# A change to a kernel

A Trainium2 kernel in raw Bass. Each change is traced through the code before it is run; then its result is given, and at the end why.

## The inputs

The reference program's inputs, by name, type and shape:

~~~text
x: float32 [32, 256, 256]
ctx_512: float32 [32, 77, 128]
L0_attn_W_theta: float32 [64, 256]
L0_attn_W_phi: float32 [64, 256]
L0_attn_W_g: float32 [256, 256]
L0_xattn_Wq: float32 [256, 1024]
L0_xattn_Wk: float32 [128, 1024]
L0_xattn_Wv: float32 [128, 1024]
L0_xattn_Wo: float32 [1024, 256]
L0_xattn_bo: float32 [256]
L0_ffn_router_indices: int32 [512, 2]
L0_ffn_routing_weights: float32 [512, 8]
L0_ffn_gate_up_proj: float32 [8, 256, 512]
L0_ffn_gate_up_proj_bias: float32 [8, 512]
L0_ffn_down_proj: float32 [8, 256, 256]
L0_ffn_down_proj_bias: float32 [8, 256]
L1_attn_Wq: float32 [256, 256]
L1_attn_Wk: float32 [256, 256]
L1_attn_Wv: float32 [256, 256]
L1_attn_Wg: float32 [256, 256]
L1_attn_Wgt: float32 [256, 16]
L1_attn_Wo: float32 [256, 256]
L1_xattn_Wq: float32 [256, 256]
L1_xattn_bq: float32 [256]
L1_xattn_Wk: float32 [128, 256]
L1_xattn_bk: float32 [256]
L1_xattn_Wv: float32 [128, 256]
L1_xattn_bv: float32 [256]
L1_ffn_gate_weight: float32 [8, 256]
L1_ffn_ln_gamma: float32 [256]
L1_ffn_ln_beta: float32 [256]
L1_ffn_wi: float32 [8, 256, 1024]
L1_ffn_wo: float32 [8, 1024, 256]
L1_ffn_conf_w1: float32 [128, 256]
L1_ffn_conf_b1: float32 [128]
L1_ffn_conf_w2: float32 [1, 128]
L1_ffn_conf_b2: float32 [1]
L1_ffn_comp_w: float32 [1, 256]
L1_ffn_comp_b: float32 [1]
~~~

## The kernel

This version passes the check below. Parts that the changes do not touch are left out, as marked.

~~~python
from contextlib import ExitStack
import concourse.bass as bass
from concourse import mybir
ALU = mybir.AluOpType
ACT = mybir.ActivationFunctionType
AX = mybir.AxisListType
F32 = mybir.dt.float32
BF16 = mybir.dt.bfloat16
I32 = mybir.dt.int32
P = 128
B, T, D = 32, 256, 256
NT = T // P
KD = D // P
LATENT = 64
def linear_attention(nc, res, ident, x_in, wthT, wphT, wgT, prefetch):
    L2 = 2 * LATENT
    with ExitStack() as ctx:
        def sb(name, shape, dt=F32):
            return ctx.enter_context(nc.sbuf_tensor("A_" + name, shape, dt))
        def psum(name, shape):
            return ctx.enter_context(nc.psum_tensor("A_" + name, shape, F32))
        def sem(name):
            return ctx.enter_context(nc.semaphore("A_" + name))
# ... lines 24 to 26 left out
        xT = sb("xT", [P, KD, T])
        tp = sb("tp", [P, 2, NT, L2])
        thetaT = sb("thetaT", [LATENT, T])
        u = sb("u", [P, KD, LATENT])
        v = sb("v", [LATENT, D])
        ps_xT = psum("ps_xT", [P, KD, T])
        ps_tp = psum("ps_tp", [P, NT, L2])
        ps_tT = psum("ps_tT", [L2, T])
# ... lines 35 to 37 left out
        weights, x_loaded, xn_ready, xT_done, xT_ready, tp_done, tp_ready = map(
            sem, "weights x_loaded xn_ready xT_done xT_ready tp_done tp_ready".split())
        tT_done, tT_ready, u_done, u_ready, v_done, v_ready, out_done, out_added = map(
            sem, "tT_done tT_ready u_done u_ready v_done v_ready out_done out_added".split())
# ... lines 42 to 172 left out
def cross_attention_weights(nc, ctx, inner):
    shapes = {"wqT": [P, inner // P, D], "wk": [P, inner], "wv": [P, inner], "wo": [P, inner // P, D], "bo": [P, D]}
    w = {k: ctx.enter_context(nc.sbuf_tensor("B_" + k, shape, F32)) for k, shape in shapes.items()}
    return w, ctx.enter_context(nc.semaphore("B_w_loaded"))
# ... lines 177 to 182 left out
def cross_attention(nc, res, ident, half, eps, ctxT, ctx_loaded, w, w_loaded):
    H, HD, S = 16, 64, ctxT.shape[2]
    INNER = H * HD
    MT = INNER // P
    Q = 4
    HQ = H // Q
    KB = 3
    G = 32
    U = T // (2 * G)
# ... lines 192 to 194 left out
    with ExitStack() as ctx:
        def sb(name, shape, dt=F32):
            return ctx.enter_context(nc.sbuf_tensor("B_" + name, shape, dt))
        def psum(name, shape):
            return ctx.enter_context(nc.psum_tensor("B_" + name, shape, F32))
# ... lines 200 to 205 left out
        xT = sb("xT", [P, 2, KD, T])
# ... lines 207 to 209 left out
        xk = sb("xk", [P, 2, KD, H, S])
# ... lines 211 to 213 left out
        rsum = sb("rsum", [P, U, 2 * HQ])
        rinv = sb("rinv", [P, U, 2 * HQ])
        pT = sb("pT", [P, KB, HQ, T])
        oT = sb("oT", [P, MT, T])
        ps_s = [psum(f"ps_s{i}", [P, 2, 512]) for i in range(2)]
        ps_m = psum("ps_m", [P, 4, 512])
        def sem(name):
            return ctx.enter_context(nc.semaphore("B_" + name))
        stats, stats_seen, aggr, var_eps, rstd_ready, xn_ready, resid_ready, ctxk_ready, ctxv_ready, pads_ready, seen = map(
            sem, "stats stats_seen aggr var_eps rstd_ready xn_ready resid_ready ctxk_ready ctxv_ready pads_ready seen".split())
        s_done, av_done, xk_done, k_done, v_done, xT_done, w_done = map(
            sem, "s_done av_done xk_done k_done v_done xT_done w_done".split())
        exp_ready, pT_ready, oT_ready, xk_ready, k_ready, v_ready, xT_ready = map(
            sem, "exp_ready pT_ready oT_ready xk_ready k_ready v_ready xT_ready".split())
        max_ready, sub_ready, sum_ready, inv_ready, prob_ready, res_ready = map(
            sem, "max_ready sub_ready sum_ready inv_ready prob_ready res_ready".split())
# ... lines 230 to 269 left out
        def _(pe):
            def transpose_x(b, bank):
                pe.wait_ge(xn_ready, b + 1)
                for k in range(KD):
                    for t in range(NT):
                        last = nc.tensor.transpose(ps_m[:, bank, k * T + t * P:k * T + (t + 1) * P],
# ... lines 276 to 312 left out
            def values(b, par):
                pe.wait_ge(pT_ready, b * U + U)
                pe.wait_ge(v_ready, b * 2 + 2)
                for r in range(2):
                    for kb in range(KB):
                        for q in range(Q):
                            rows = slice(q * G, (q + 1) * G)
                            for c in range(2):
                                last = nc.tensor.matmul(ps_m[c * HD:(c + 1) * HD, q, r * T:(r + 1) * T], v[rows, par, kb, 2 * r + c],
# ... lines 322 to 331 left out
            def even(b, j, prev, more):
                nb = b + 1
                pe.wait_ge(sub_ready, b * U + 1)
# ... lines 335 to 337 left out
                pe.wait_ge(sub_ready, b * U + 2)
# ... lines 339 to 352 left out
                pe.wait_ge(sub_ready, b * U + 3)
                scores(0, 1)
                pe.wait_ge(sub_ready, b * U + 4)
# ... lines 356 to 360 left out
            def odd(b, j, more):
                nb = b + 1
                pe.wait_ge(sub_ready, b * U + 1)
                scores(2, 1)
                project_out(b - 1, 0, 0)
                pe.wait_ge(sub_ready, b * U + 2)
# ... lines 367 to 370 left out
                if more:
# ... lines 372 to 384 left out
                    pe.wait_ge(sub_ready, b * U + 3)
                    pe.wait_ge(xk_ready, j * NA + 12)
                    scores(0, 0)
                    pe.wait_ge(sub_ready, b * U + 4)
# ... lines 389 to 418 left out
        def _(act):
            def exponential(b, u):
                p = prob[:, u % 2].rearrange("p g h k -> p (g h) k")[:, :, 0:S]
                act.wait_ge(sub_ready, b * U + u + 1)
# ... lines 423 to 446 left out
            def copy_oT(b):
                act.wait_ge(av_done, b + 1)
                for r in range(2):
                    nc.scalar.activation(oT[:, 4 * r:4 * r + 4], ps_m[:, :, r * T:(r + 1) * T], ACT.Copy).then_inc(oT_ready, 1)
# ... lines 451 to 498 left out
        def _(dve):
# ... lines 500 to 516 left out
            def shift(b, u):
                sc = ps_s[u % 2][:, :, 0:HQ * S].rearrange("p g (h k) -> p g h k", k=S)
                m = mx[:, u % 2].rearrange("p (g h) -> p g h", g=2)
                dve.wait_ge(s_done, b * U + u + 1)
                nc.vector.tensor_reduce(m, sc, AX.X, ALU.max).then_inc(max_ready, 1)
                dve.wait_ge(max_ready, b * U + u + 1)
                nc.vector.tensor_tensor(prob[:, u % 2, :, :, 0:S], sc, m.unsqueeze(3).to_broadcast([P, 2, HQ, S]),
                                        ALU.subtract).then_inc(sub_ready, 1)
            def normalise(b, u, first=False):
                p = prob[:, u % 2].rearrange("p g h k -> p (g h) k")[:, :, 0:S]
                dve.wait_ge(exp_ready, b * U + u + 1)
                nc.vector.tensor_reduce(rsum[:, u], p, AX.X, ALU.add).then_inc(sum_ready, 1)
                dve.wait_ge(sum_ready, b * U + u + 1)
                nc.vector.reciprocal(rinv[:, u], rsum[:, u]).then_inc(inv_ready, 1)
                dve.wait_ge(inv_ready, b * U + u + 1)
                nc.vector.tensor_tensor(p, p, rinv[:, u].unsqueeze(2).to_broadcast([P, 2 * HQ, S]), ALU.mult).then_inc(prob_ready, 1)
                dve.wait_ge(prob_ready, b * U + u + 1)
# ... lines 534 to 574 left out
def expert_ffn(nc, res, ident, half, idx_d, rw_d, wgu_d, bgu_d, wdn_d, bdn_d, prefetch):
    E, NTOK = wgu_d.shape[0], idx_d.shape[0]
    TI = NTOK // P
    NB = NTOK // T
    with ExitStack() as ctx:
        def sb(name, shape, dt=F32):
            return ctx.enter_context(nc.sbuf_tensor("C_" + name, shape, dt))
        def psum(name, shape):
            return ctx.enter_context(nc.psum_tensor("C_" + name, shape, F32))
# ... lines 584 to 607 left out
        def sem(name):
            return ctx.enter_context(nc.semaphore("C_" + name))
        in_loaded, gu_loaded0, gu_loaded1, dn_loaded0, dn_loaded1, step, stats, aggr, var_eps, rstd_ready, xn_ready = map(
            sem, "in_loaded gu_loaded0 gu_loaded1 dn_loaded0 dn_loaded1 step stats aggr var_eps rstd_ready xn_ready".split())
        xT_done, xT_ready, coef_ready, cT_done, cT_ready, bias_done, acc_init = map(
            sem, "xT_done xT_ready coef_ready cT_done cT_ready bias_done acc_init".split())
        h_done, h_read, sig_ready, inter_step, inter_ready, d_done, d_read = map(
            sem, "h_done h_read sig_ready inter_step inter_ready d_done d_read".split())
# ... lines 616 to 776 left out
RET_H, RET_D = 16, 16
RET_U = 4
# ... lines 779 to 789 left out
def retention_weights(nc, ctx):
    shapes = {"wqk": [P, KD, 2 * D], "wvg": [P, KD, 2 * D], "wgt": [P, KD, RET_H], "wo": [P, KD, D], "upto": [P, P],
              "after": [P, P], "head_mask": [P, 2], "block_mask": [P, P], "pick": [P, RET_H, T]}
    w = {k: ctx.enter_context(nc.sbuf_tensor("D_" + k, shape, BF16 if k == "pick" else F32)) for k, shape in shapes.items()}
    return w, ctx.enter_context(nc.semaphore("D_w_loaded"))
def load_retention_weights(sp, w, w_loaded, i):
    for name in ("wqk", "wvg", "wgt", "wo"):
        sp.dma_start(w[name][:], i["L1_attn_" + name].rearrange("(k p) n -> p k n", p=P)).then_inc(w_loaded, 16)
    for name in ("upto", "after", "head_mask", "block_mask", "pick"):
        sp.dma_start(w[name][:], i[name]).then_inc(w_loaded, 16)
def gated_retention(nc, res, ident, half, eps, w, w_loaded, prefetch):
    H, HD, U = RET_H, RET_D, RET_U
    HT = H // 2
    with ExitStack() as ctx:
        def sb(name, shape, dt=F32):
            return ctx.enter_context(nc.sbuf_tensor("D_" + name, shape, dt))
        def psum(name, shape):
            return ctx.enter_context(nc.psum_tensor("D_" + name, shape, F32))
        wqk, wvg, wgt, wo, upto, after, head_mask, block_mask, pick = (w[k] for k in (
            "wqk", "wvg", "wgt", "wo",
            "upto",
            "after",
            "head_mask",
            "block_mask",
            "pick"))
        st = sb("st", [P, NT, 6])
        mv = sb("mv", [P, NT, 2])
        veps = sb("veps", [P, NT])
        r1 = sb("r1", [P, NT])
        r1sq = sb("r1sq", [P, NT])
        var1 = sb("var1", [P, NT])
        var1_eps = sb("var1_eps", [P, NT])
        r2 = sb("r2", [P, NT])
        rstd = sb("rstd", [P, NT])
        xn = sb("xn", [P, NT, D])
        xT = sb("xT", [P, KD, T])
        qk = sb("qk", [P, NT, 2, D])
        v_raw = sb("v_raw", [P, NT, D])
        g_raw = sb("g_raw", [P, NT, D])
        v = sb("v", [P, NT, H // 2, 3, HD])
        sq = sb("sq", [P, 3, NT, D])
        ssq = sb("ssq", [P, 3, NT])
        msq = sb("msq", [P, 3, NT])
        half6 = sb("half6", [P, 3, NT])
        half32 = sb("half32", [P, NT, H])
        rms = sb("rms", [P, 3, NT])
        za = sb("za", [P, NT, H])
        zm = sb("zm", [P, NT, H])
        ze = sb("ze", [P, NT, H])
        zl = sb("zl", [P, NT, H])
# ... lines 840 to 846 stand in the diff
        kd = sb("kd", [P, D])
        qdT = sb("qdT", [P, 2, P])
        state = sb("state", [P, 2, P])
        dexp = sb("dexp", [P, 2, HT * P])
        att = sb("att", [P, 2, HT, P])
        oT = sb("oT", [P, 2, T])
        o_raw = sb("o_raw", [P, NT, D])
        osq = sb("osq", [P, NT, H, HD])
        oss = sb("oss", [P, NT, H])
        oms = sb("oms", [P, NT, H])
        orms = sb("orms", [P, NT, H])
        eg = sb("eg", [P, NT, D])
        sg = sb("sg", [P, NT, D])
        y = sb("y", [P, NT, D])
        yT = sb("yT", [P, KD, T])
        ps_e = psum("ps_e", [P, 2, 512])
        ps_s = psum("ps_s", [P, 2, 512])
        ps_f = [psum(f"ps_f{i}", [P, 512]) for i in range(2)]
        ps_c = psum("ps_c", [P, 512])
        ps_oT = psum("ps_oT", [P, 2, T])
        c_bc, c_bcT, c_z = ps_c[:, 0:2 * H], ps_c[:, 64:64 + T], ps_c[:, 384:384 + NT * H]
        def sem(name):
            return ctx.enter_context(nc.semaphore("D_" + name))
        set_ready, stats, seen, aggr, var_eps, rstd_ready, xn_ready, resid_ready = map(
            sem, "set_ready stats seen aggr var_eps rstd_ready xn_ready resid_ready".split())
        xT_done, qk_done, vg_done, z_done, bc_done, bcT_done, qkT_done, qdT_done = map(
            sem, "xT_done qk_done vg_done z_done bc_done bcT_done qkT_done qdT_done".split())
        e_done, s_done, st_done, av_done, o_done, yT_done, w_done = map(
            sem, "e_done s_done st_done av_done o_done yT_done w_done".split())
        xT_ready, qk_raw, vg_raw, ssq_ready, ze_ready, zl_ready, dec_ready, qkT_ready, qdT_ready = map(
            sem, "xT_ready qk_raw vg_raw ssq_ready ze_ready zl_ready dec_ready qkT_ready qdT_ready".split())
        exp_ready, oT_ready, osq_ready, o_ready, eg_ready, yT_ready, norm_step = map(
# ... lines 879 to 885 stand in the diff
        block = ctx.enter_context(nc.Block())
        def steps(engine, body):
            body(0, prev=False, nxt=True, nxt2=True)
            with engine.Fori(1, B - 2) as b:
                body(b, prev=True, nxt=True, nxt2=True)
            body(B - 2, prev=True, nxt=True, nxt2=False)
            body(B - 1, prev=True, nxt=False, nxt2=False)
# ... lines 893 to 904 stand in the diff
        @block.gpsimd
        def _(pool):
            def norm_scale(b, double):
                pool.wait_ge(aggr, b + 1)
                nc.gpsimd.tensor_tensor(veps[:], mv[:, :, 1], eps[:], ALU.add).then_inc(var_eps, 1)
                pool.wait_ge(var_eps, b + 1)
                if not double:
                    nc.gpsimd.tensor_tensor(rstd[:], veps[:], half[:], ALU.pow).then_inc(rstd_ready, 1)
                    return
                n = (b - 2) * 5
                nc.gpsimd.tensor_tensor(r1[:], veps[:], half[:], ALU.pow).then_inc(norm_step, 1)
                pool.wait_ge(norm_step, n + 1)
                nc.gpsimd.tensor_tensor(r1sq[:], r1[:], r1[:], ALU.mult).then_inc(norm_step, 1)
                pool.wait_ge(norm_step, n + 2)
                nc.gpsimd.tensor_tensor(var1[:], r1sq[:], mv[:, :, 1], ALU.mult).then_inc(norm_step, 1)
                pool.wait_ge(norm_step, n + 3)
                nc.gpsimd.tensor_tensor(var1_eps[:], var1[:], eps[:], ALU.add).then_inc(norm_step, 1)
                pool.wait_ge(norm_step, n + 4)
                nc.gpsimd.tensor_tensor(r2[:], var1_eps[:], half[:], ALU.pow).then_inc(norm_step, 1)
                pool.wait_ge(norm_step, n + 5)
                nc.gpsimd.tensor_tensor(rstd[:], r1[:], r2[:], ALU.mult).then_inc(rstd_ready, 1)
            def keep_residual(b):
                pool.wait_ge(xn_ready, b + 1)
                nc.gpsimd.tensor_copy(res[:, b], xn[:]).then_inc(resid_ready, 1)
            def qkv_scale(b):
                pool.wait_ge(ssq_ready, b * 6 + 6)
                pool.sem_inc(seen)
                nc.gpsimd.tensor_scalar(msq[:], ssq[:], 1.0 / D, 1e-6, ALU.mult, ALU.add).then_inc(msq_ready, 1)
                pool.wait_ge(msq_ready, b + 1)
                nc.gpsimd.tensor_tensor(rms[:], msq[:], half6[:], ALU.pow).then_inc(rms_ready, 1)
            def decayed(b):
                pool.wait_ge(qk_ready, b + 1)
                pool.wait_ge(dec_ready, b + 1)
                for dst, c, w, n in ((qd, 1, 0, 0), (kd, 0, 1, 1)):
                    last = nc.gpsimd.tensor_tensor(dst[:].rearrange("p (h d) -> p h d", d=HD),
                                                   qk[:, c, w].rearrange("p (h d) -> p h d", d=HD),
                                                   dec[:, n].unsqueeze(2).to_broadcast([P, H, HD]), ALU.mult)
                last.then_inc(kqd_ready, 1)
            def causal(b, n):
                pool.wait_ge(att_raw, b * U + n + 1)
                pool.sem_inc(seen)
                nc.gpsimd.affine_select(out=att[:, n % 2], in_=att[:, n % 2], compare_op=ALU.is_ge, fill=0.0, base=0,
                                        pattern=[[0, HT], [1, P]], channel_multiplier=-1).then_inc(att_ready, 1)
            def out_scale(b):
                pool.wait_ge(oss_ready, b + 1)
                pool.sem_inc(seen)
                nc.gpsimd.tensor_scalar(oms[:], oss[:], 1.0 / HD, 1e-6, ALU.mult, ALU.add).then_inc(oms_ready, 1)
                pool.wait_ge(oms_ready, b + 1)
                nc.gpsimd.tensor_tensor(orms[:], oms[:], half32[:], ALU.pow).then_inc(orms_ready, 1)
            def body(b, prev, nxt, nxt2):
                causal(b, 0)
                if prev:
                    out_scale(b - 1)
                if nxt2:
                    norm_scale(b + 2, True)
                causal(b, 1)
                if nxt2:
                    keep_residual(b + 2)
                causal(b, 2)
                if nxt:
                    qkv_scale(b + 1)
                causal(b, 3)
                if nxt:
                    pool.wait_ge(st_done, b + 1)
                    decayed(b + 1)
            for i in range(3):
# ... lines 971 to 979 stand in the diff
            qkv_scale(0)
            decayed(0)
            steps(pool, body)
            out_scale(B - 1)
        @block.tensor
        def _(pe):
            def transpose_x(b):
                pe.wait_ge(xn_ready, b + 1)
                for k in range(KD):
                    for t in range(NT):
                        last = nc.tensor.transpose(ps_f[0][:, k * T + t * P:k * T + (t + 1) * P],
                                                   xn[:, t, k * P:(k + 1) * P], ident[:])
                last.then_inc(xT_done, 1)
            def project(b, t, w, bank, done):
                for k in range(KD):
                    last = nc.tensor.matmul(ps_f[bank][:], xT[:, k, t * P:(t + 1) * P], w[:, k], start=k == 0, stop=k == KD - 1)
                last.then_inc(done, 1)
            def gates(b):
                for t in range(NT):
                    for k in range(KD):
                        last = nc.tensor.matmul(c_z[:, t * H:(t + 1) * H], xT[:, k, t * P:(t + 1) * P], wgt[:, k],
                                                start=k == 0, stop=k == KD - 1)
                last.then_inc(z_done, 1)
            def running_sums(b):
                pe.wait_ge(ld_ready, b + 1)
                nc.tensor.matmul(c_bc[:, 0:H], upto[:], ld[:, 1, 1, 0:H], start=True, stop=True)
                nc.tensor.matmul(c_bc[:, H:2 * H], after[:], ld[:, 0, 1, 0:H], start=True, stop=True).then_inc(bc_done, 1)
                for c in range(NT):
                    last = nc.tensor.matmul(c_bcT[:, c * P:(c + 1) * P], ld[:, c].rearrange("p s h -> p (s h)"), upto[:],
                                            start=True, stop=True)
                last.then_inc(bcT_done, 1)
            def transpose_qk(b, c, bank):
                pe.wait_ge(qk_ready, b + 1)
# ... lines 1013 to 1022 left out
            def exponents(b, n):
                c, r = n // 2, n % 2
                heads = pick[:].rearrange("p (f g e) (c i) -> p c g f e i", f=2, e=2, c=NT)
                for bank in range(2):
                    last = nc.tensor.matmul(ps_e[:, bank], F[:, c], heads[:, c, 2 * r + bank], start=True, stop=True)
                last.then_inc(e_done, 1)
            def products(b, n):
                c, r = n // 2, n % 2
                for bank in range(2):
                    rows = slice(32 * (2 * r + bank), 32 * (2 * r + bank) + 32)
                    for hf in range(2):
                        last = nc.tensor.matmul(ps_s[:, bank, hf * T:(hf + 1) * T], kT[rows, c, hf],
                                                q2T[rows, c, hf].rearrange("p e i -> p (e i)"), start=True, stop=True)
                last.then_inc(s_done, 1)
            def values(b, n):
                c, r = n // 2, n % 2
                pe.wait_ge(att_ready, b * U + n + 1)
                for e in range(2):
                    for hf in range(2):
                        for bank in range(2):
                            pair = hf * 4 + 2 * r + bank
                            rows = slice(32 * (2 * hf + bank), 32 * (2 * hf + bank) + 32)
                            last = nc.tensor.matmul(ps_oT[rows, r, c * P:(c + 1) * P],
                                                    v[:, c, pair].rearrange("p a d -> p (a d)")[:, e * HD:e * HD + 32],
                                                    att[:, n % 2, bank * 4 + hf * 2 + e],
                                                    start=n == 0 and e == 0, stop=n == U - 1 and e == 1, skip_group_check=True)
                last.then_inc(av_done, 1)
            def state_update(b):
                for hf in range(2):
                    last = nc.tensor.matmul(ps_f[0][:, hf * P:(hf + 1) * P], kd[:, hf * P:(hf + 1) * P],
                                            v[:, 0, hf * 4:(hf + 1) * 4, 0:3:2], start=True, stop=True)
                last.then_inc(st_done, 1)
            def cross(b):
                pe.wait_ge(state_ready, b + 1)
                for r in range(2):
                    for hf in range(2):
                        nc.tensor.matmul(ps_oT[hf * 64:(hf + 1) * 64, r, P:T], state[:, hf, r * 64:(r + 1) * 64], qdT[:, hf],
                                         start=False, stop=False, skip_group_check=True)
            def transpose_o(b):
                pe.wait_ge(oT_ready, b + 1)
                for t in range(NT):
                    for r in range(2):
                        last = nc.tensor.transpose(ps_f[1][:, t * D + r * P:t * D + (r + 1) * P],
                                                   oT[:, r, t * P:(t + 1) * P], ident[:])
                last.then_inc(o_done, 1)
            def transpose_y(b):
                pe.wait_ge(y_ready, b + 1)
                for k in range(KD):
                    for t in range(NT):
                        last = nc.tensor.transpose(ps_f[0][:, k * T + t * P:k * T + (t + 1) * P],
                                                   y[:, t, k * P:(k + 1) * P], ident[:])
                last.then_inc(yT_done, 1)
            def project_out(b):
                pe.wait_ge(yT_ready, b + 1)
                for t in range(NT):
                    for k in range(KD):
                        last = nc.tensor.matmul(ps_f[0][:, t * D:(t + 1) * D], yT[:, k, t * P:(t + 1) * P], wo[:, k],
                                                start=k == 0, stop=k == KD - 1)
# ... lines 1081 to 1087 stand in the diff
                if nxt:
                    transpose_x(nb)
                if prev:
                    pe.wait_ge(qdT_ready, b + 1)
                    transpose_o(b - 1)
                pe.wait_ge(exp_ready, b * U + 1)
                exponents(b, 1)
                if nxt:
                    pe.wait_ge(xT_ready, nb + 1)
                    project(nb, 0, wqk, 0, qk_done)
                    pe.wait_ge(dec_ready, b + 1)
                    gates(nb)
                pe.wait_ge(att_raw, b * U + 1)
                products(b, 1)
                pe.wait_ge(qdT_ready, b + 1)
                if prev:
                    pe.wait_ge(o_ready, b)
                if nxt:
                    project(nb, 1, wqk, 1, qk_done)
                pe.wait_ge(v_ready, b + 1)
                if prev:
                    pe.wait_ge(oT_ready, b)
                values(b, 0)
                pe.wait_ge(exp_ready, b * U + 2)
                exponents(b, 2)
                if nxt:
                    pe.wait_ge(qk_raw, b * 2 + 3)
                    project(nb, 0, wvg, 0, vg_done)
                pe.wait_ge(att_raw, b * U + 2)
                products(b, 2)
                if nxt:
                    pe.wait_ge(qk_raw, b * 2 + 4)
                    project(nb, 1, wvg, 1, vg_done)
                    running_sums(nb)
                values(b, 1)
                if prev:
                    if nxt:
                        pe.wait_ge(vg_raw, b * 2 + 3)
                    transpose_y(b - 1)
                pe.wait_ge(exp_ready, b * U + 3)
                exponents(b, 3)
                pe.wait_ge(att_raw, b * U + 3)
# ... lines 1130 to 1136 left out
                elif nxt:
                    pe.wait_ge(vg_raw, b * 2 + 3)
                state_update(b)
                if nxt:
# ... lines 1141 to 1144 left out
                if nxt:
# ... lines 1146 to 1149 left out
            pe.wait_ge(set_ready, 1)
# ... lines 1151 to 1170 left out
        def _(act):
            def exponential(b, n):
                act.wait_ge(e_done, b * U + n + 1)
# ... lines 1174 to 1196 left out
            def border_decay(b):
                act.wait_ge(bcT_done, b + 1)
                nc.scalar.activation(dec[:].rearrange("p n h -> p (n h)"), c_bc, ACT.Exp).then_inc(dec_ready, 1)
# ... lines 1200 to 1208 left out
            def copy_oT(b):
                act.wait_ge(av_done, b * U + U)
# ... lines 1211 to 1213 left out
                nc.scalar.activation(osq[:].rearrange("p t h d -> p (t h d)"), ps_f[1][:], ACT.Square).then_inc(osq_ready, 1)
            def copy_o(b):
                nc.scalar.activation(o_raw[:].rearrange("p t d -> p (t d)"), ps_f[1][:], ACT.Copy).then_inc(o_ready, 1)
            def gate_exp(b):
                nc.scalar.activation(eg[:], g_raw[:], ACT.Exp, scale=-1.0).then_inc(eg_ready, 1)
            def copy_y(b):
                act.wait_ge(yT_done, b + 1)
                nc.scalar.activation(yT[:].rearrange("p k t -> p (k t)"), ps_f[0][:], ACT.Copy).then_inc(yT_ready, 1)
            def body(b, prev, nxt, nxt2):
                nb = b + 1
                if prev:
                    copy_oT(b - 1)
                exponential(b, 0)
                if nxt:
                    copy_x(nb)
                if prev:
                    out_squares(b - 1)
                    copy_o(b - 1)
                exponential(b, 1)
                act.wait_ge(vg_raw, b * 2 + 2)
                gate_exp(b)
                if nxt:
                    act.wait_ge(kqd_ready, b + 1)
                    copy_qk(nb, 0)
                    squares_qk(nb, 0)
                    copy_qk(nb, 1)
                    softplus(nb)
                act.wait_ge(att_raw, b * U + 1)
                exponential(b, 2)
                if nxt:
                    squares_qk(nb, 1)
                    act.wait_ge(sg_ready, b + 1)
# ... lines 1246 to 1253 stand in the diff
                exponential(b, 3)
                if nxt:
                    copy_qkT(nb, 0, 1)
                    copy_qkT(nb, 1, 0)
                    copy_qdT(nb)
            act.wait_ge(w_loaded, LOADED)
            copy_x(0)
            for t in range(NT):
                copy_qk(0, t)
                squares_qk(0, t)
            for t in range(NT):
                copy_vg(0, t)
                squares_v(0, t)
            softplus(0)
            border_decay(0)
            copy_qkT(0, 0, 1)
            copy_qkT(0, 1, 0)
            copy_qdT(0)
            steps(act, body)
            copy_oT(B - 1)
            out_squares(B - 1)
            copy_o(B - 1)
            copy_y(B - 1)
        @block.vector
        def _(dve):
            def norm_stats(b):
                for t in range(NT):
                    last = nc.vector.bn_stats(st[:, t], res[:, b, t])
                last.then_inc(stats, 1)
                dve.wait_ge(stats, b + 1)
                dve.sem_inc(seen)
                for t in range(NT):
                    last = nc.vector.bn_aggr(mv[:, t], st[:, t])
                last.then_inc(aggr, 1)
            def norm_apply(b):
                dve.wait_ge(rstd_ready, b + 1)
                dve.wait_ge(xT_done, b)
                dve.wait_ge(resid_ready, b)
                for t in range(NT):
                    last = nc.vector.tensor_scalar(xn[:, t], res[:, b, t], mv[:, t, 0:1], rstd[:, t:t + 1], ALU.subtract, ALU.mult)
                last.then_inc(xn_ready, 1)
            def scale_qk(b):
                dve.wait_ge(rms_ready, b + 1)
                for t in range(NT):
                    for w in range(2):
                        last = nc.vector.tensor_scalar(qk[:, t, w], qk[:, t, w], rms[:, w, t:t + 1], None, ALU.mult)
                last.then_inc(qk_ready, 1)
            def scale_v(b):
                for t in range(NT):
                    last = nc.vector.tensor_scalar(v[:, t, :, 0:3:2], v_raw[:, t].rearrange("p (a e d) -> p a e d", e=2, d=HD),
                                                   rms[:, 2, t:t + 1], None, ALU.mult)
                last.then_inc(v_ready, 1)
            def gate_parts(b):
                dve.wait_ge(z_done, b + 1)
                nc.vector.tensor_scalar(zm[:].rearrange("p t h -> p (t h)"), c_z, 0.0, None, ALU.min).then_inc(z_step, 1)
                dve.wait_ge(z_step, b + 1)
                nc.vector.scalar_tensor_tensor(za[:].rearrange("p t h -> p (t h)"), c_z, 0.0, zm[:].rearrange("p t h -> p (t h)"),
                                               ALU.max, ALU.subtract).then_inc(z_ready, 1)
            def log_decay(b):
                dve.wait_ge(zl_ready, b + 1)
                dve.wait_ge(z_ready, b + 1)
# ... lines 1315 to 1324 stand in the diff
                dve.wait_ge(f_step, b * 3 + 2)
                nc.vector.tensor_copy(f[64:P], fr[64:P]).then_inc(f_step, 1)
                dve.wait_ge(f_step, b * 3 + 3)
                nc.vector.tensor_tensor(f[96:P], fr[96:P], f[96:P], ALU.subtract).then_inc(f_ready, 1)
            def attend(b, n):
                dve.wait_ge(exp_ready, b * U + n + 1)
                dve.wait_ge(s_done, b * U + n + 1)
                nc.vector.tensor_tensor(att[:, n % 2].rearrange("p h i -> p (h i)"), ps_s[:].rearrange("p a n -> p (a n)"),
                                        dexp[:, n % 2], ALU.mult).then_inc(att_raw, 1)
            def copy_state(b):
                dve.wait_ge(st_done, b + 1)
                nc.vector.tensor_tensor(state[:], ps_f[0][:, 0:2 * P].rearrange("p (f n) -> p f n", f=2),
                                        block_mask[:].unsqueeze(1).to_broadcast([P, 2, P]), ALU.mult).then_inc(state_ready, 1)
            def out_sums(b):
                dve.wait_ge(osq_ready, b + 1)
                nc.vector.tensor_reduce(oss[:], osq[:], AX.X, ALU.add).then_inc(oss_ready, 1)
            def gated_out(b):
                dve.wait_ge(orms_ready, b + 1)
                dve.wait_ge(o_ready, b + 1)
                dve.wait_ge(yT_done, b)
                nc.vector.tensor_tensor(y[:].rearrange("p t (h d) -> p (t h) d", d=HD),
                                        o_raw[:].rearrange("p t (h d) -> p (t h) d", d=HD),
                                        orms[:].rearrange("p t h -> p (t h)").unsqueeze(2).to_broadcast([P, NT * H, HD]),
                                        ALU.mult).then_inc(y_step, 1)
                dve.wait_ge(y_step, b + 1)
                nc.vector.tensor_tensor(y[:], y[:], sg[:], ALU.mult).then_inc(y_ready, 1)
            def silu_inverse(b):
                dve.wait_ge(eg_ready, b + 1)
                nc.vector.tensor_scalar(eg[:], eg[:], 1.0, None, ALU.add).then_inc(sg_step, 1)
                dve.wait_ge(sg_step, b * 2 + 1)
                nc.vector.reciprocal(eg[:], eg[:]).then_inc(sg_step, 1)
            def silu_gate(b):
                dve.wait_ge(sg_step, b * 2 + 2)
                nc.vector.tensor_tensor(sg[:], g_raw[:], eg[:], ALU.mult).then_inc(sg_ready, 1)
            def add_out(b):
                dve.wait_ge(resid_ready, b + 1)
                dve.wait_ge(w_done, b + 1)
                nc.vector.tensor_tensor(res[:, b], res[:, b], ps_f[0][:].rearrange("p (t d) -> p t d", t=NT), ALU.add)\
                    .then_inc(res_ready, 1)
            def body(b, prev, nxt, nxt2):
                nb = b + 1
                attend(b, 0)
                if prev:
                    out_sums(b - 1)
                if nxt2:
                    norm_stats(b + 2)
                silu_inverse(b)
                attend(b, 1)
                if nxt:
                    gate_parts(nb)
                if prev:
                    gated_out(b - 1)
                    dve.wait_ge(y_ready, b)
                silu_gate(b)
                if nxt:
# ... lines 1380 to 1392 stand in the diff
                    add_out(b - 1)
                copy_state(b)
                if nxt:
                    dve.wait_ge(av_done, b * U + 4)
                    scale_v(nb)
            for b in range(2):
                norm_stats(b)
                norm_apply(b)
            dve.wait_ge(set_ready, 1)
# ... lines 1402 to 1408 stand in the diff
            out_sums(B - 1)
            gated_out(B - 1)
            add_out(B - 1)
def single_attention_weights(nc, ctx, S):
    shapes = {"bq": [P, KD], "bk": [P, KD], "wqT": [P, KD, D], "wk": [P, D], "wv": [P, D], "bv": [S, D]}
    w = {k: ctx.enter_context(nc.sbuf_tensor("E_" + k, shape, F32)) for k, shape in shapes.items()}
    return w, ctx.enter_context(nc.semaphore("E_w_loaded"))
def load_single_attention_weights(sp, nc, w, w_loaded, i):
    with nc.allow_non_contiguous_dma("biases, one element a partition"):
        sp.dma_start(w["bq"][:], i["L1_xattn_bq"].rearrange("(k p) -> p k", p=P)).then_inc(w_loaded, 16)
        sp.dma_start(w["bk"][:], i["L1_xattn_bk"].rearrange("(k p) -> p k", p=P)).then_inc(w_loaded, 16)
    sp.dma_start(w["wqT"][:], i["L1_xattn_WqT"].rearrange("(k p) n -> p k n", p=P)).then_inc(w_loaded, 16)
    sp.dma_start(w["wk"][:], i["L1_xattn_Wk"]).then_inc(w_loaded, 16)
    sp.dma_start(w["wv"][:], i["L1_xattn_Wv"]).then_inc(w_loaded, 16)
    S = w["bv"].shape[0]
    sp.dma_start(w["bv"][:], i["L1_xattn_bv"].rearrange("(a n) -> a n", a=1).partition_broadcast(S)).then_inc(w_loaded, 16)
def cross_attention_and_tokens(nc, res, ident, ctxT, w, w_loaded, logits, gammaT, betaT, gateT, x5_d, out):
    S = ctxT.shape[2]
    E = logits.shape[2]
    EPS = 1e-5
    GROUP = 4
    with ExitStack() as ctx:
        def sb(name, shape, dt=F32):
            return ctx.enter_context(nc.sbuf_tensor("E_" + name, shape, dt))
        def psum(name, shape):
            return ctx.enter_context(nc.psum_tensor("E_" + name, shape, F32))
        def sem(name):
            return ctx.enter_context(nc.semaphore("E_" + name))
        wqT, wk, wv, bq, bk, bv = (w[k] for k in ("wqT", "wk", "wv", "bq", "bk", "bv"))
        bq_rows = sb("bq_rows", [P, KD, P])
        half = sb("half", [P, 2, NT])
        eps = sb("eps", [P, 2, NT])
        eps_n = sb("eps_n", [P, 2, NT])
# ... lines 1442 to 1451 left out
        xT = sb("xT", [P, KD, T])
# ... lines 1453 to 1462 left out
        tokT = sb("tokT", [P, KD, T])
        fin = sb("fin", [P, B, NT, D])
        ps_x = psum("ps_x", [P, KD, T])
# ... lines 1466 to 1471 left out
        ps_n = psum("ps_n", [P, KD, T])
        k_out, kq_out, s_out = (x[:, 0:2 * S].rearrange("p (k s) -> p k s", k=2) for x in (ps_k, ps_kq, ps_s))
        l_out = ps_k[:, 256:256 + NT * E].rearrange("p (t e) -> p t e", t=NT)
        set_ready, bias_ready, stats, seen, aggr, var_eps, rstd_ready, xn_ready, resid_ready, ctx_ready = map(
            sem, "set_ready bias_ready stats seen aggr var_eps rstd_ready xn_ready resid_ready ctx_ready".split())
        xT_done, k_done, kq_done, v_done, s_done, pT_done, o_done, nT_done, l_done = map(
            sem, "xT_done k_done kq_done v_done s_done pT_done o_done nT_done l_done".split())
        xT_ready, k_ready, kq_ready, v_ready, max_ready, exp_ready, pT_ready, inv_ready, res_ready = map(
            sem, "xT_ready k_ready kq_ready v_ready max_ready exp_ready pT_ready inv_ready res_ready".split())
        scale_step, scale_ready, n5_ready, x5_ready, tok_ready, l_ready, x5_out, fin_out = map(
            sem, "scale_step scale_ready n5_ready x5_ready tok_ready l_ready x5_out fin_out".split())
        block = ctx.enter_context(nc.Block())
        def steps(engine, body):
            def parts(b):
                return dict(att=b < B, nxt=b + 1 < B, nxt2=b + 2 < B, sums=1 <= b <= B, x5=2 <= b <= B + 1, tok=b >= 3)
            for b in range(3):
                body(b, **parts(b))
            with engine.Fori(3, B - 2) as b:
                body(b, att=True, nxt=True, nxt2=True, sums=True, x5=True, tok=True)
# ... lines 1491 to 1503 left out
        def _(pool):
# ... lines 1505 to 1527 left out
            def body(b, att, nxt, nxt2, sums, x5, tok):
# ... lines 1529 to 1539 left out
            nc.gpsimd.memset(eps_n[:, 1], EPS / 4).then_inc(set_ready, 1)
            pool.wait_ge(set_ready, 1)
# ... lines 1542 to 1548 left out
        def _(pe):
# ... lines 1550 to 1602 left out
            def body(b, att, nxt, nxt2, sums, x5, tok):
# ... lines 1604 to 1607 left out
                if nxt:
# ... lines 1609 to 1611 left out
                if nxt:
# ... lines 1613 to 1616 left out
                if nxt:
# ... lines 1618 to 1630 left out
        def _(act):
# ... lines 1632 to 1655 left out
            def body(b, att, nxt, nxt2, sums, x5, tok):
                if nxt:
# ... lines 1658 to 1664 left out
                if nxt:
# ... lines 1666 to 1673 left out
        def _(dve):
# ... lines 1675 to 1726 left out
            def body(b, att, nxt, nxt2, sums, x5, tok):
# ... lines 1728 to 1745 left out
                if nxt:
# ... lines 1747 to 1760 left out
def route(nc, ones, logits, before, table, capacity, xg, prefetch):
# ... lines 1762 to 1765 left out
    with ExitStack() as ctx:
        def sb(name, shape, dt=F32):
            return ctx.enter_context(nc.sbuf_tensor("G_" + name, shape, dt))
        def sem(name):
            return ctx.enter_context(nc.semaphore("G_" + name))
# ... lines 1771 to 1776 left out
        first = sb("first", [P, NTILE])
# ... lines 1778 to 1804 left out
        consts, chain, shifted_ready, expo_ready, onehot_ready, parts_ready, content_ready, counted, match_ready, placed = map(
            sem, "consts chain shifted_ready expo_ready onehot_ready parts_ready content_ready counted match_ready placed".split())
# ... lines 1807 to 1908 left out
def moe_ffn(nc, ident, half, gammaT, betaT, table, x5_d, xg, wi, wo, w_in, wi_d, wo_d, out, capacity):
    E, _, I = wi_d.shape
# ... lines 1911 to 1914 left out
    with ExitStack() as ctx:
        def sb(name, shape, dt=F32):
            return ctx.enter_context(nc.sbuf_tensor("H_" + name, shape, dt))
        def psum(name, shape):
            return ctx.enter_context(nc.psum_tensor("H_" + name, shape, F32))
        def sem(name):
            return ctx.enter_context(nc.semaphore("H_" + name))
# ... lines 1922 to 1934 left out
        gathered0, gathered1, staged, kept, scattered = map(
            sem, "gathered0 gathered1 staged kept scattered".split())
        stats, seen, aggr, var_eps, rstd_ready, ng_ready, xT_done, tok_ready, h_done, h_ready, d_done, sum_ready, fin_ready = map(
            sem, "stats seen aggr var_eps rstd_ready ng_ready xT_done tok_ready h_done h_ready d_done sum_ready fin_ready".split())
# ... lines 1939 to 2104 left out
def program(nc, i, out):
    with ExitStack() as ctx:
# ... lines 2107 to 2111 left out
        ctxT = ctx.enter_context(nc.sbuf_tensor("ctxT", [P, B, i["ctxT"].shape[2]], F32))
        set_ready = ctx.enter_context(nc.semaphore("set_ready"))
        ctx_loaded = ctx.enter_context(nc.semaphore("ctx_loaded"))
        with nc.Block() as block:
            @block.gpsimd
            def _(pool):
                nc.gpsimd.memset(half[:], -0.5)
                nc.gpsimd.memset(eps[:], 1e-5)
                nc.gpsimd.memset(ones[:], 1.0).then_inc(set_ready, 1)
                pool.wait_ge(set_ready, 1)
# ... lines 2122 to 2130 left out
        NTOK, E = B * T, i["L1_ffn_wi"].shape[0]
        before = ctx.enter_context(nc.sbuf_tensor("before", [P, P], F32))
# ... lines 2133 to 2137 left out
        with ExitStack() as single:
# ... lines 2139 to 2154 left out
            x5_d = nc.dram_tensor("x5_d", (NTOK, D), F32, kind="Internal").ap()
# ... lines 2156 to 2158 left out
        I = wi_d.shape[2]
        xg = ctx.enter_context(nc.sbuf_tensor("xg", [P, 2, CAPACITY // P, D], F32))
        wi = ctx.enter_context(nc.sbuf_tensor("wi", [P, 2, KD, I], F32))
        wo = ctx.enter_context(nc.sbuf_tensor("wo", [P, 2, I // P, D], F32))
# ... lines 2163 to 2169 left out
def kernel(**inputs):
# ... lines 2171 to 2178 left out
    arrays["L0_xattn_WqT"] = given["L0_xattn_Wq"].T
    for k in ("L0_attn_W_theta", "L0_attn_W_phi", "L0_attn_W_g"):
        arrays[k + "T"] = given[k].T
# ... lines 2182 to 2189 left out
    arrays["L1_xattn_WqT"], arrays["L1_ffn_gateT"] = given["L1_xattn_Wq"].T, given["L1_ffn_gate_weight"].T
# ... lines 2191 to 2201 left out
    arrays["pick"] = -np.repeat(of_head[:, :, None], T, 2).astype(ml_dtypes.bfloat16)
    arrays = {k: np.ascontiguousarray(a) for k, a in arrays.items()}
    ins = {k: nc.dram_tensor("in_" + k, a.shape, mybir.dt.from_np(a.dtype), kind="ExternalInput").ap() for k, a in arrays.items()}
    out = nc.dram_tensor("out", (B, T, D), F32, kind="ExternalOutput").ap()
# ... lines 2206 to 2208 left out
~~~

## The check

Each version is built for the chip and then run in the instruction-level simulator with its race detector on. The run must end, and the outputs must be finite and agree with the reference within bounds. A version can fail by a data race, a semaphore race, a deadlock, NaN or inf, wrong values, a read of memory that it has not written, or a refusal by the build. The simulator fills memory that was never written with NaN and refuses most reads of bytes that still belong to an earlier tile.

## Change 1, to the kernel above

~~~diff
--- before.py
+++ after.py
@@ -840,7 +840,9 @@
         ld = sb("ld", [P, NT, 4, 32])
         dec = sb("dec", [P, 2, H])
         F = sb("F", [P, NT, P], BF16)
+        split = sb("split", [P, NT, P], BF16)
         Fr = sb("Fr", [P, NT, P])
+        sums_d = nc.dram_tensor("sums_d", (96, T), BF16, kind="Internal").ap()
         q2T = sb("q2T", [P, NT, 2, 2, P])
         kT = sb("kT", [P, NT, 2, P])
         qd = sb("qd", [P, D])
@@ -879,7 +881,7 @@
             sem, "exp_ready oT_ready osq_ready o_ready eg_ready yT_ready norm_step".split())
         z_step, z_ready, ld_ready, f_step, f_ready, qk_ready, v_ready, att_raw, state_ready, oss_ready = map(
             sem, "z_step z_ready ld_ready f_step f_ready qk_ready v_ready att_raw state_ready oss_ready".split())
-        flat_ready, zero_ready = map(sem, "flat_ready zero_ready".split())
+        flat_ready, spilled = map(sem, "flat_ready spilled".split())
         y_step, y_ready, sg_step, sg_ready, res_ready = map(sem, "y_step y_ready sg_step sg_ready res_ready".split())
         msq_ready, rms_ready, kqd_ready, att_ready, oms_ready, orms_ready = map(
             sem, "msq_ready rms_ready kqd_ready att_ready oms_ready orms_ready".split())
@@ -893,12 +895,17 @@
         LOADED = 16 * RET_LOADS
         @block.sync
         def _(sp):
-            def flatten_sums(b):
+            def flatten_sums(b, first=False):
                 sp.wait_ge(f_ready, b + 1)
-                for h in range(H):
-                    sp.dma_start(pick[0:3, h], F[32 + h:P:32].rearrange("p c i -> p (c i)")).then_inc(flat_ready, 16)
+                sp.dma_start(sums_d, split[32:P].rearrange("p c i -> p (c i)")).then_inc(spilled, 16)
+                if not first:
+                    sp.wait_ge(e_done, b * U)
+                sp.dma_start(F[32:P], split[32:P]).then_inc(flat_ready, 16)
+                sp.wait_ge(spilled, b * 16 + 16)
+                sp.dma_start(pick[0:3], sums_d.rearrange("(s h) n -> s h n", s=3)[:, 0:H]).then_inc(flat_ready, 16)
             sp.wait_ge(w_loaded, LOADED)
-            flatten_sums(0)
+            sp.wait_ge(set_ready, 1)
+            flatten_sums(0, first=True)
             prefetch(sp)
             with sp.Fori(1, B) as b:
                 flatten_sums(b)
@@ -971,9 +978,8 @@
                 nc.gpsimd.memset(half6[:, i], -0.5)
             nc.gpsimd.memset(half32[:], -0.5)
             nc.gpsimd.memset(v[:], 0.0)
-            nc.gpsimd.memset(ld[:], 0.0).then_inc(zero_ready, 1)
-            pool.wait_ge(zero_ready, 1)
-            nc.gpsimd.memset(ld[0:1, :, 0, 0:3], 16.0).then_inc(set_ready, 1)
+            nc.gpsimd.memset(F[0:32], 1.0)
+            nc.gpsimd.memset(ld[:], 0.0).then_inc(set_ready, 1)
             for b in range(2):
                 norm_scale(b, False)
                 keep_residual(b)
@@ -1081,7 +1087,7 @@
                 last.then_inc(w_done, 1)
             def body(b, prev, nxt, nxt2):
                 nb = b + 1
-                pe.wait_ge(flat_ready, b * 16 * H + 16 * H)
+                pe.wait_ge(flat_ready, b * 32 + 32)
                 exponents(b, 0)
                 pe.wait_ge(qkT_ready, b * 2 + 2)
                 products(b, 0)
@@ -1246,8 +1252,8 @@
                     copy_vg(nb, 0)
                     squares_v(nb, 0)
                     copy_vg(nb, 1)
+                    border_decay(nb)
                     squares_v(nb, 1)
-                    border_decay(nb)
                 if prev:
                     copy_y(b - 1)
                 act.wait_ge(att_raw, b * U + 2)
@@ -1315,10 +1321,12 @@
                 for s in (1, 2, 3):
                     last = nc.vector.tensor_tensor(ld[:, :, s, 0:H], zm[:], zl[:], ALU.subtract)
                 last.then_inc(ld_ready, 1)
-            def split_sums(b):
-                f, fr = F[:].rearrange("p c i -> p (c i)"), Fr[:].rearrange("p c i -> p (c i)")
+            def split_sums(b, first=False):
+                f, fr = split[:].rearrange("p c i -> p (c i)"), Fr[:].rearrange("p c i -> p (c i)")
                 dve.wait_ge(dec_ready, b + 1)
                 dve.wait_ge(bcT_done, b + 1)
+                if not first:
+                    dve.wait_ge(flat_ready, b * 32)
                 nc.vector.tensor_copy(f, c_bcT).then_inc(f_step, 1)
                 dve.wait_ge(f_step, b * 3 + 1)
                 nc.vector.tensor_tensor(fr[64:P], c_bcT[64:P], f[64:P], ALU.subtract).then_inc(f_step, 1)
@@ -1380,13 +1388,12 @@
                     log_decay(nb)
                 dve.wait_ge(av_done, b * U + 1)
                 attend(b, 2)
+                if nxt:
+                    split_sums(nb)
                 if nxt2:
                     norm_apply(b + 2)
                 if nxt:
                     scale_qk(nb)
-                if nxt:
-                    dve.wait_ge(e_done, b * U + 4)
-                    split_sums(nb)
                 dve.wait_ge(av_done, b * U + 2)
                 attend(b, 3)
                 if prev:
@@ -1402,7 +1409,7 @@
             gate_parts(0)
             log_decay(0)
             scale_qk(0)
-            split_sums(0)
+            split_sums(0, first=True)
             scale_v(0)
             dve.wait_ge(w_loaded, LOADED)
             steps(dve, body)
~~~

### Trace

1. The diff, in order.
   - Buffers: new SBUF `split` [P, 2, 128] bf16 (512 B a partition), new DRAM `sums_d` (96, 256) bf16.
   - Semaphores: `zero_ready` goes, `spilled` comes.
   - SP `flatten_sums`: 16 small DMAs F to `pick` become a spill (split to `sums_d`), a copy (split to `F[32:P]`) and a load (`sums_d` to `pick[0:3]`). There is a new `e_done` wait, and SP also waits on `set_ready`.
   - Pool: `F[0:32]` is set to 1.0. The write of 16.0 to `ld` and its wait go. `set_ready` moves to the `ld` memset.
   - PE: the `flat_ready` target becomes `b * 32 + 32`.
   - ACT: `border_decay(nb)` moves before `squares_v(nb, 1)`.
   - DVE: `split_sums` writes `split`, waits `flat_ready >= b * 32` unless first, moves before `norm_apply(b + 2)`, and loses `wait_ge(e_done, b * U + 4)`.

2. Shapes. `split[32:P].rearrange("p c i -> p (c i)")` is [96, 256], as is `sums_d`. Splitting `(s h)` with s=3 gives h=32, and `[:, 0:H]` gives [3, 16, 256]. `pick[0:3]` is [3, 16, 256]. Row s*32+h of `sums_d` is partition 32+32s+h. The old source `F[32 + h:P:32]` named partitions 32+h, 64+h, 96+h for rows 0, 1, 2, so the mapping is the same. Every side is bf16, so no DMA on the SP queue casts. Last dims are contiguous and partitions come from dim 0 on each SBUF side.

3. Is the DRAM round trip ordered? The Trainium skill (DMA page) says two DMAs on one queue are not ordered, so the full completion semaphore is needed. SP waits `spilled >= b*16+16` before the load. Trip 0: 16. Trip 1: 32. Trip 31: 512. Each spill is one DMA adding 16, and the next one starts only after the previous wait passed, so no partial counts mix. This closes the write-then-read.

4. Can the next spill overwrite `sums_d` while the load of trip b still reads it? Spill b+1 waits `f_ready >= b+2`. That increment ends `split_sums(b+1)`, which waited `flat_ready >= (b+1)*32`. Trip b adds 16 for the F copy and 16 for the load, so the target needs both complete. The same wait covers DVE rewriting `split` while the F copy reads it. The spill's read of `split` is covered too, because the load was issued only after `spilled` was full.

5. Two DMAs share `flat_ready` in flight. Could a wait pass on mixed parts? The only targets are multiples of 32: PE at b=0 wants 32, at b=1 64, at b=31 1024. DVE at index 1 wants 32, at index 31 992. No trip b+1 increment can occur before trip b's 32 have landed (step 4), so each target means all data of its trip.

6. Writes of `F[32:P]` and `pick[0:3]` against PE's reads. `exponents` adds one to `e_done`, U=4 per b. The SP wait `e_done >= b*4` at b=1 is 4, meaning `exponents(0, 3)` has completed; at b=31 it is 124. Both DMAs follow it in SP's program. PE reads them again only after `flat_ready`. For b=0, SP waits `w_loaded`, so the initial load of `pick` is complete. The removed DVE wait protected F, which DVE no longer writes; `split` and `Fr` are not read by PE. Closed.

7. `F[0:32]`. The writer is the Pool memset, before the `ld` memset that increments `set_ready`. The skill's GPSIMD page says consecutive Pool instructions are no barrier between cores. However, each core takes its own instructions in order and completion needs all eight cores, so completion of `ld` implies completion of F. PE has `pe.wait_ge(set_ready, 1)` before its work, so rows 0 to 31 are written before the first read. DMAs touch rows 32 to 127 only. A Pool memset into SBUF is legal.

8. Is 1.0 the right value? Formerly rows 0 to 2 of `c_bcT` were 16 * `upto[0, i]`. The exponent is a difference of running sums: `pick` rows from 32 on carry minus one per head, and rows 0 to 2 carry the sums flattened. The two halves weigh equally only if 16 * `upto[0, i]` is 1, so `upto` holds 1/16. Then 1.0 is equal to the old value. Rows 3 to 31 of F were 0 and are now 1, so they multiply `pick` rows 3 to 31. Those rows come from `of_head`, whose construction is left out. If zero they add nothing; if it held head marks there, exponents would shift. The printed lines show marks being needed only in the three groups from row 32. This stays a residual risk.

9. Removal of the 16.0 row from `ld`. `c_bc` reads slot 1 only. `c_bcT` rows 0 to 31 come from slot 0, now all zero, and land in `split[0:32]`, which no DMA reads. The columns H to 31 of the slots remain zero, so every row in `split[32:P]` is written and finite. `zero_ready` has no remaining printed use. The `set_ready` count stays one for this block.

10. `split_sums` chain. `f` copies all rows; `fr[64:P]` is the remainder; `f[64:P]` rounds it; `f[96:P]` takes the second remainder. The three `f_step` increments and targets b*3+1..3 are unchanged. `f_ready` rises after the last. SP's wait for that completion covers earlier DVE writes: each step waited for the one before.

11. Does the earlier position on DVE make a cycle? In a middle body b, `split_sums(nb)` waits `dec_ready >= nb+1`, set by `border_decay(nb)`, which needs `bcT_done`. PE reaches `running_sums(nb)` after `values(b, 0)` (`att_ready` b*4+1, Pool's first act in the body), `products(b, 2)` (`att_raw` b*4+2) and `ld_ready` from `log_decay(nb)`, which DVE issues before `attend(b, 2)`. ACT needs `sg_ready >= b+1`, given by `silu_gate(b)` earlier still. Pool may stall at `keep_residual(b + 2)` until `norm_apply(b + 2)`, now later. Only `causal(b, 2)` and beyond wait behind that, while `running_sums(nb)` precedes even `values(b, 1)`. The printed parts of ACT's path up to `border_decay` need nothing after that stall. The wait `flat_ready >= nb*32` is already met, since PE's body b opened on that value. SP then needs `e_done` nb*4 from `exponents(b, 3)`, which does not need trip nb's DMAs. In the last body (nxt false) none is issued, and SP's loop ends at b=31. No cycle.

12. PSUM bank of `ps_c`. DVE's reads in `split_sums` start after `dec_ready` (ACT finished) and `bcT_done` (PE finished). The next PE write is `gates(nb+1)`, after body nb's `flat_ready` wait, which follows `f_ready`. The new order keeps PE, ACT and DVE apart in that bank.

13. `border_decay` before `squares_v(nb, 1)`. It writes `dec`, whose reader `decayed(b)` is finished by ACT's `kqd_ready >= b+1` wait. Does anyone take `dec_ready` as a sign that `squares_v` ended? `decayed` also waits `qk_ready`, which rests on `ssq_ready` b*6+6, hence on all squares. `gates` and `split_sums` touch neither `sq` nor `v_raw`. The body of `squares_v` is left out, but it keeps its place after `copy_vg(nb, 1)`.

14. Weighing. The riskiest new access is the `pick[0:3]` load, overwriting a matmul operand from DRAM just spilled; `sp.wait_ge(e_done, b * U)` and `sp.wait_ge(spilled, b * 16 + 16)` close it. The reuse of `split` is closed by `flat_ready, b * 32`. No printed line gives a fault. What remains is the unseen content of `pick` rows 3 to 31, which would give wrong values, and the 512 B of extra space. The forecast is a pass.

Verdict before the run: it passes the check (chance of passing: 86 in 100).

### Result

The version passed the check. It also gave the right result on a Trainium2 chip.

## Why change 1 passed

A near version failed with a data race:

~~~text
PsumBankConflict: PSUM bank conflict (core 0): Activation READ(D_ps_c) and the earlier DVE READ(D_ps_c) both use PSUM bank 6, partitions 0-31, and nothing orders them: the earlier instruction is DVE instruction #1345 and engine Activation is only synchronized with DVE instructions through #1340.
Prior Instruction I-3857 : DVE TensorCopy wait:S[D_bcT_done]>=1 out=[dt.bfloat16@D_split_set:[[256, 128], [1, 256]]] in=[dt.float32@D_ps_c_set+64:[[512, 128], [1, 256]]]  update:S[D_f_step]++1
[cut]
~~~

From that version to this one:

~~~diff
--- before.py
+++ after.py
@@ -1253,6 +1253,6 @@
                     squares_v(nb, 0)
                     copy_vg(nb, 1)
+                    border_decay(nb)
                     squares_v(nb, 1)
-                    border_decay(nb)
                 if prev:
                     copy_y(b - 1)
@@ -1324,4 +1324,5 @@
             def split_sums(b, first=False):
                 f, fr = split[:].rearrange("p c i -> p (c i)"), Fr[:].rearrange("p c i -> p (c i)")
+                dve.wait_ge(dec_ready, b + 1)
                 dve.wait_ge(bcT_done, b + 1)
                 if not first:
~~~

The easiest place to break is bank `ps_c`. `c_bc` and `c_bcT` are slices of it. ACT reads `c_bc` in `border_decay`, and DVE reads `c_bcT` in `split_sums`. `bcT_done` releases both reads but does not order them against each other. The line that orders them is `dve.wait_ge(dec_ready, b + 1)`: `dec_ready` is incremented by the ACT activation itself, so DVE starts after ACT has finished.

The near version lacks that line. Its printed `TensorCopy` waits only for `S[D_bcT_done]>=1` and reads `D_ps_c_set+64`, so it is the first copy of `split_sums(0)`. The ACT reader is likely `border_decay(0)`, since its instruction is cut off. ACT was synchronized with DVE only through #1340, and the copy is #1345. The decisive rule comes from the message and agrees with the Trainium skill's PSUM page: ScalarE and VectorE must not access one bank and quadrant at once, even when both read. The passing kernel already had the line.

The new buffers also hold. `spilled` at `b * 16 + 16` orders the DRAM write before the load. `sp.wait_ge(e_done, b * U)` protects `F` and `pick`. `flat_ready` at `b * 32` protects `split`, and the load's full count protects `sums_d` from the next spill.

The trace in hindsight. The forecast was right. Step 12 decided it: DVE reads in `split_sums` after `dec_ready` and `bcT_done`, and `gates(nb+1)` follows body nb's `flat_ready` wait. The near run confirms that the first of these waits matters. Step 14 ranked the `pick[0:3]` load as riskiest; no run shows a failure there (not run).

The recounted targets stand: 512 for `spilled`, 1024 and 992 for `flat_ready`, 124 for `e_done`.

Step 8 inferred 1/16 in `upto` and left `pick` rows 3 to 31 open. The correct outputs in the simulator and on the chip settle that these cause no error beyond the bounds, but do not print the values. Step 13 rested partly on the left-out body of `squares_v`, and step 11 on left-out ACT lines.

To carry over. When a change moves or retargets a ScalarE or VectorE access to a PSUM bank that both engines use, check that a wait on one engine's completed access orders the other, even if both only read and use disjoint columns; a shared wait on the matmul does not do it.
